# Ordering of the duplicate-row copies on the SP queue and the deviation-count wait of the last two batches' normalisation in the second MoE stage

A Trainium2 kernel in raw Bass, reviewed for correctness before it was run.

## The reference

~~~python
import numpy as np
import jax
import jax.numpy as jnp
def _softmax(x, axis=-1):
    return jax.nn.softmax(x, axis=axis)
def _gelu(x):
    return jax.nn.gelu(x, approximate=True)
def _silu(x):
    return jax.nn.silu(x)
def _sigmoid(x):
    return jax.nn.sigmoid(x)
def _layernorm(x, axis=-1, eps=1e-05):
    m = jnp.mean(x, axis=axis, keepdims=True)
    v = jnp.var(x, axis=axis, keepdims=True)
    return (x - m) / jnp.sqrt(v + eps)
def _scatter_add(tgt, idx, src, axis=0):
    return tgt.at[idx].add(src)
def _segment_sum(src, seg, n):
    return jax.ops.segment_sum(src, seg, n)
kernel_name = 'mk_macaron_d1_jaxref_r8_c78214'
def setup_inputs(seed: int=0):
    np.random.seed(seed)
    _w = jnp.asarray
    def _L0_attn_setup():
        import jax, jax.numpy as jnp
        import numpy as np
        import math
        DIM = 128
        NUM_HEADS = 8
        HEAD_DIM = DIM // NUM_HEADS // 2
        DEPTH = 6
        LAMBDA_INIT = 0.8 - 0.6 * math.exp(-0.3 * DEPTH)
        EPS = 1e-05
        key = jax.random.key(seed)
        ks = jax.random.split(key, 10)
        B, S = (2, 256)
        x = jax.random.normal(ks[0], (B, S, DIM), dtype=jnp.float32)
        sc = DIM ** (-0.5)
        Wq = jax.random.normal(ks[1], (DIM, DIM), dtype=jnp.float32) * sc
        Wk = jax.random.normal(ks[2], (DIM, DIM), dtype=jnp.float32) * sc
        Wv = jax.random.normal(ks[3], (DIM, DIM), dtype=jnp.float32) * sc
        Wo = jax.random.normal(ks[4], (DIM, DIM), dtype=jnp.float32) * sc
        lq1 = jax.random.normal(ks[5], (HEAD_DIM,), dtype=jnp.float32) * 0.1
        lk1 = jax.random.normal(ks[6], (HEAD_DIM,), dtype=jnp.float32) * 0.1
        lq2 = jax.random.normal(ks[7], (HEAD_DIM,), dtype=jnp.float32) * 0.1
        lk2 = jax.random.normal(ks[8], (HEAD_DIM,), dtype=jnp.float32) * 0.1
        return {'x': x, 'Wq': Wq, 'Wk': Wk, 'Wv': Wv, 'Wo': Wo, 'lq1': lq1, 'lk1': lk1, 'lq2': lq2, 'lk2': lk2}
    _L0_attn_in = _L0_attn_setup()
    def _L0_ffn_setup():
        import jax, jax.numpy as jnp
        import numpy as np
        E = 8
        K = 2
        D = 128
        F = 512
        EPS = 1e-05
        def _layernorm(h, g, b):
            mu = h.mean(axis=-1, keepdims=True)
            var = ((h - mu) ** 2).mean(axis=-1, keepdims=True)
            return (h - mu) * jax.lax.rsqrt(var + EPS) * g[:, None, :] + b[:, None, :]
        key = jax.random.key(seed)
        ks = jax.random.split(key, 8)
        B, S = (2, 256)
        x = jax.random.normal(ks[0], (B, S, D), dtype=jnp.float32)
        Wr = jax.random.normal(ks[1], (D, E), dtype=jnp.float32) / np.sqrt(D)
        br = jnp.zeros((E,), dtype=jnp.float32)
        W1 = jax.random.normal(ks[2], (E, D, F), dtype=jnp.float32) / np.sqrt(D)
        b1 = jnp.zeros((E, F), dtype=jnp.float32)
        g1 = jnp.ones((E, F), dtype=jnp.float32)
        be1 = jnp.zeros((E, F), dtype=jnp.float32)
        W2 = jax.random.normal(ks[3], (E, F, D), dtype=jnp.float32) / np.sqrt(F)
        b2 = jnp.zeros((E, D), dtype=jnp.float32)
        g2 = jnp.ones((E, D), dtype=jnp.float32)
        be2 = jnp.zeros((E, D), dtype=jnp.float32)
        return {'x': x, 'Wr': Wr, 'br': br, 'W1': W1, 'b1': b1, 'g1': g1, 'be1': be1, 'W2': W2, 'b2': b2, 'g2': g2, 'be2': be2}
    _L0_ffn_in = _L0_ffn_setup()
    _d = {'L0_attn_x': _L0_attn_in['x'], 'L0_attn_Wq': _L0_attn_in['Wq'], 'L0_attn_Wk': _L0_attn_in['Wk'], 'L0_attn_Wv': _L0_attn_in['Wv'], 'L0_attn_Wo': _L0_attn_in['Wo'], 'L0_attn_lq1': _L0_attn_in['lq1'], 'L0_attn_lk1': _L0_attn_in['lk1'], 'L0_attn_lq2': _L0_attn_in['lq2'], 'L0_attn_lk2': _L0_attn_in['lk2'], 'L0_ffn_Wr': _L0_ffn_in['Wr'], 'L0_ffn_br': _L0_ffn_in['br'], 'L0_ffn_W1': _L0_ffn_in['W1'], 'L0_ffn_b1': _L0_ffn_in['b1'], 'L0_ffn_g1': _L0_ffn_in['g1'], 'L0_ffn_be1': _L0_ffn_in['be1'], 'L0_ffn_W2': _L0_ffn_in['W2'], 'L0_ffn_b2': _L0_ffn_in['b2'], 'L0_ffn_g2': _L0_ffn_in['g2'], 'L0_ffn_be2': _L0_ffn_in['be2']}
    _x0 = _d['L0_attn_x']
    _d['L0_attn_x'] = jax.random.normal(jax.random.fold_in(jax.random.key(seed), 1), (8, 256, 128), dtype=_x0.dtype)
    del _x0
    return _d
def reference(L0_attn_x, L0_attn_Wq, L0_attn_Wk, L0_attn_Wv, L0_attn_Wo, L0_attn_lq1, L0_attn_lk1, L0_attn_lq2, L0_attn_lk2, L0_ffn_Wr, L0_ffn_br, L0_ffn_W1, L0_ffn_b1, L0_ffn_g1, L0_ffn_be1, L0_ffn_W2, L0_ffn_b2, L0_ffn_g2, L0_ffn_be2):
    def _L0_attn_ref(x, Wq, Wk, Wv, Wo, lq1, lk1, lq2, lk2):
        import jax, jax.numpy as jnp
        import numpy as np
        import math
        DIM = 128
        NUM_HEADS = 8
        HEAD_DIM = DIM // NUM_HEADS // 2
        DEPTH = 6
        LAMBDA_INIT = 0.8 - 0.6 * math.exp(-0.3 * DEPTH)
        EPS = 1e-05
        B, S, D = x.shape
        H, hd = (NUM_HEADS, HEAD_DIM)
        scaling = hd ** (-0.5)
        q = (x @ Wq.T).reshape(B, S, 2 * H, hd).transpose(0, 2, 1, 3) * scaling
        k = (x @ Wk.T).reshape(B, S, 2 * H, hd).transpose(0, 2, 1, 3)
        v = (x @ Wv.T).reshape(B, S, H, 2 * hd).transpose(0, 2, 1, 3)
        scores = jnp.einsum('bhqd,bhkd->bhqk', q, k)
        scores = jnp.nan_to_num(scores)
        causal = jnp.triu(jnp.full((S, S), -jnp.inf, dtype=scores.dtype), 1)
        attn = jax.nn.softmax(scores + causal, axis=-1)
        lam1 = jnp.exp(jnp.sum(lq1 * lk1))
        lam2 = jnp.exp(jnp.sum(lq2 * lk2))
        lam = lam1 - lam2 + LAMBDA_INIT
        attn = attn.reshape(B, H, 2, S, S)
        w = attn[:, :, 0] - lam * attn[:, :, 1]
        o = jnp.einsum('bhqk,bhkd->bhqd', w, v)
        o = o * jax.lax.rsqrt(jnp.mean(o * o, axis=-1, keepdims=True) + EPS)
        o = o * (1.0 - LAMBDA_INIT)
        o = o.transpose(0, 2, 1, 3).reshape(B, S, H * 2 * hd)
        return o @ Wo.T
    def _L0_ffn_ref(x, Wr, br, W1, b1, g1, be1, W2, b2, g2, be2):
        import jax, jax.numpy as jnp
        import numpy as np
        E = 8
        K = 2
        D = 128
        F = 512
        EPS = 1e-05
        def _layernorm(h, g, b):
            mu = h.mean(axis=-1, keepdims=True)
            var = ((h - mu) ** 2).mean(axis=-1, keepdims=True)
            return (h - mu) * jax.lax.rsqrt(var + EPS) * g[:, None, :] + b[:, None, :]
        B, S, _ = x.shape
        xt = x.reshape(-1, D)
        logits = xt @ Wr + br
        p = jax.nn.softmax(logits, axis=-1)
        probs, idx = jax.lax.top_k(p, K)
        probs = probs / probs.sum(axis=-1, keepdims=True)
        h = jnp.einsum('td,edf->etf', xt, W1) + b1[:, None, :]
        h = _layernorm(jax.nn.relu(h), g1, be1)
        y = jnp.einsum('etf,efd->etd', h, W2) + b2[:, None, :]
        y = _layernorm(jax.nn.relu(y), g2, be2)
        gate = (jax.nn.one_hot(idx, E, dtype=x.dtype) * probs[..., None]).sum(axis=1)
        out = jnp.einsum('te,etd->td', gate, y)
        return out.reshape(B, S, D)
    x = L0_attn_x
    x = x + 0.5 * _L0_ffn_ref(_layernorm(x, axis=-1), L0_ffn_Wr, L0_ffn_br, L0_ffn_W1, L0_ffn_b1, L0_ffn_g1, L0_ffn_be1, L0_ffn_W2, L0_ffn_b2, L0_ffn_g2, L0_ffn_be2)
    x = x + _L0_attn_ref(_layernorm(x, axis=-1), L0_attn_Wq, L0_attn_Wk, L0_attn_Wv, L0_attn_Wo, L0_attn_lq1, L0_attn_lk1, L0_attn_lq2, L0_attn_lk2)
    x = x + 0.5 * _L0_ffn_ref(_layernorm(x, axis=-1), L0_ffn_Wr, L0_ffn_br, L0_ffn_W1, L0_ffn_b1, L0_ffn_g1, L0_ffn_be1, L0_ffn_W2, L0_ffn_b2, L0_ffn_g2, L0_ffn_be2)
    return x
_drawn_inputs = setup_inputs
def setup_inputs(seed=0):
    import zlib
    import numpy as np
    out = dict(_drawn_inputs(seed))
    spreads = {'L0_ffn_br': (0.0, 0.1),
     'L0_ffn_b1': (0.0, 0.1),
     'L0_ffn_g1': (1.0, 0.2),
     'L0_ffn_be1': (0.0, 0.1),
     'L0_ffn_b2': (0.0, 0.1),
     'L0_ffn_g2': (1.0, 0.2),
     'L0_ffn_be2': (0.0, 0.1)}
    factors = {'L0_attn_lq1': 3.871, 'L0_attn_lk1': 3.058}
    for name, (base, spread) in spreads.items():
        noise = np.random.default_rng([zlib.crc32(name.encode()), seed]).standard_normal(out[name].shape)
        drawn = base * np.exp(spread * noise) if base else spread * noise
        out[name] = jnp.asarray(drawn.astype(out[name].dtype))
    for name, factor in factors.items():
        out[name] = (out[name] * factor).astype(out[name].dtype)
    return out
~~~

## The kernel before

This version failed with a semaphore race:

~~~text
SemaphoreRace: Pool (I-1300) waits for semaphore $162 f1_xnst >= 176, which can be met by SP (I-128) (incremented it to 176) and also by SP (I-132) (incremented it to 208): on hardware the wait may pass after either.
~~~

Parts that the change does not touch are left out, as marked.

~~~python
from contextlib import ExitStack
import math
import concourse.bass as bass
from concourse import mybir
F32 = mybir.dt.float32
BF16 = mybir.dt.bfloat16
I32 = mybir.dt.int32
U32 = mybir.dt.uint32
ALU = mybir.AluOpType
ACT = mybir.ActivationFunctionType
X = mybir.AxisListType.X
P = 128
BATCH, SEQ, DIM = 8, 256, 128
TOK = BATCH * SEQ
TT = TOK // P
NE, TOPK, FF = 8, 2, 512
FC = FF // P
SLOT_TILES = TOPK * TOK // P + NE - 1
PAIRS = (SLOT_TILES + 1) // 2
EPS = 1e-5
BIG = 3.0e38
HEADS, HD, SUB = 8, 8, 16
VD = DIM // HEADS
SLOTS, MAXSLOT = 8, 6
LAMBDA_INIT = 0.8 - 0.6 * math.exp(-0.3 * 6)
GUARD = 2.0 ** 60
A_STEPS, B_STEPS, D_STEPS = 8, 3, 5
PACK = 8
YBASE = TOPK * TT
YRING = 4
ROW = DIM + 1
HALF = TT // 2
NOWHERE = 16384.0
# ... lines 34 to 56 left out
def build(nc, x, Wq, Wk, Wv, Wo, lq1, lk1, lq2, lk2, Wr, br, W1, b1, g1, be1, W2, b2, g2, be2, out, stages=("f1", "at", "f2")):
    with ExitStack() as ctx:
        def sb(name, shape, dt=F32):
            return ctx.enter_context(nc.sbuf_tensor(name, shape, dt))
        def sem(name):
            return ctx.enter_context(nc.semaphore(name))
        banks = ctx.enter_context(nc.psum_tensor("bank", [P, 8, 512], F32))
        bank = [banks[:, i, :] for i in range(8)]
        quad = banks[:, 3:7, :]
        xn_dram = nc.dram_tensor("xn_scratch", [TOK, DIM], F32).ap()
        y_dram = nc.dram_tensor("y_scratch", [YBASE + TOPK * TOK + 40 * P, DIM], F32).ap()
        xr_dram = nc.dram_tensor("xr_scratch", [NE * TOK + (NE - 1) * P, ROW], F32).ap()
# ... lines 69 to 201 left out
        wrow = early[:, 5120:5120 + 4 * DIM].rearrange("p (j d) -> p j d", j=4)
        wqkvo = sb("wqkvo", [P, 4, DIM])
        lam_in = sb("lam_in", [P, 4, HD])
        lam_p = sb("lam_p", [P, 2, HD])
        lam_s = sb("lam_s", [P, 2])
        lam_e = sb("lam_e", [P, 2])
        neg_lam = sb("neg_lam", [P, 1])
        ast = sb("ast", [P, 2, 6])
        amv = sb("amv", [P, 2, 2])
        ave = sb("ave", [P, 2])
        ars = sb("ars", [P, 2])
        axT = sb("axT", [P, 2 * P])
        cmat = hT[:, 0, 1, 0:P]
        qk = hT[:, 0, 0, :].rearrange("p (a u d) -> p a u d", a=2, u=2)
        part = hT[:, 1].bitcast(BF16).rearrange("p j f -> p (j f)")[:, 0:3 * 4 * DIM].rearrange("p (j w e) -> p j w e", j=3, w=2)
        q6 = sb("q6", [P, 2 * SUB, SLOTS, HD], BF16)
        k6 = sb("k6", [P, 2 * SUB, SLOTS, HD], BF16)
        vaug = sb("vaug", [P, 2, 2, HEADS, 32])
        oTs = turned_o[:, 0:2 * 2 * 2 * P].rearrange("p (s a e) -> p s a e", s=2, a=2)
        kT = wide16[:].rearrange("p (u g e) -> p u g e", u=2, g=HEADS)
        qT = wide32[:].bitcast(BF16).rearrange("p (u g e) -> p u g e", u=2, g=HEADS)
        mxT = sb("mxT", [P, 3 * P], BF16)
        sel = sb("sel", [P, HEADS], BF16)
        sel2 = sb("sel2", [P, 2, HEADS])
        mx = sb("mx", [P, 2 * SUB])
        mpart = sb("mpart", [P, 2, P], BF16)
        diag8 = early[:, 0:TT * P].rearrange("p (t k e) -> p t k e", k=TOPK, e=P)
        yk_last = early[:, TT * P:].rearrange("p (t k e) -> p t k e", k=TOPK, e=P)
        prob = early[:].rearrange("p (g s e) -> p g s e", g=HEADS, s=2)
        rsum = sb("rsum", [P, 2, SUB])
        ow = sb("ow", [P, 2, SUB, VD])
        od = sb("od", [P, 2, HEADS, VD])
        osq = turned_o[:, 2 * 2 * 2 * P:].rearrange("p (u a e) -> p u a e", u=2, a=HEADS)
        oms = sb("oms", [P, 2 * HEADS])
        orr = sb("orr", [P, 2 * HEADS])
        vnew = sb("vnew", [P, 2, DIM])
        oT = sb("oT", [P, 2 * P])
        a_names = ("wT wTc lam lame var rs xn xTp xTc proj qkv vc kcopy kTp kTc qTp qTc s smax mparts mTp mTc "
                   "st prob o oTv ot ow msq rms onorm oTp oTc res x2 vaug astep bstep dstep").split()
        A = {n: sem(f"at_{n}") for n in a_names}
        names = {"f1": "xnst oh slotp", "f2": "base pos sc"}
        common = ("mv sd xn xnTp xnTc lgp top gexp picked rankp slot eid "
                  "xg0 xg1 xg2 xg3 xTp xTc h relu bn mv1 sq1 hTp hTc A ya mv2 sq2 yz yf yst0 yst1 "
                  "dest yld0 yld1 pcomb comb lstep gsum gTp gTc be2 be2a")
        sems = {k: {n: sem(f"{k}_{n}") for n in f"{names[k]} {common}".split()} for k in stages if k != "at"}
        block = ctx.enter_context(nc.Block())
        N_IDENT, N_REP, N_EPS, N_MASK, N_CENTER, N_ROWS, NCONST = 1, 2, 3, 5, 6, 12, 16
        NMASK, NBIAS = 18, 10
        ROWS = 16 * 2 * TOPK
        EMPTIED = 16 + 16 * (NE + 1)
        def landed(b):
            return (b // 2 + b % 2) * ROWS
        def first_row(t, k):
            u = TOPK * t + k
            return sems["f1"][f"xg{u}"], 16 * len(range(u, SLOT_TILES, 4)) + 16
        def loads(b):
            ring = (sems["f2"]["yld0"], sems["f2"]["yld1"], sems["f1"]["dest"], s_ld_w2)
            return ring[b % 4], 16 * (b // 4 + 1) + (16 if b % 4 == 3 else 0)
        def moe_sync(sp, S, first):
            if first:
                sp.wait_ge(S["xn"], TT)
                sp.dma_start(xn_dram.rearrange("(p t) d -> p t d", p=P), xn).then_inc(S["xnst"], 16)
            if first:
                for p in range(PAIRS):
                    k = min(2, SLOT_TILES - 2 * p)
                    sp.wait_ge(S["yf"], p + 1)
                    sp.dma_start(y_dram[2 * p * P:(2 * p + k) * P, :].rearrange("(j p) d -> p j d", p=P), yo[:, p % 2, 0:k, :]
                                 ).then_inc(S[f"yst{p % 2}"], 16)
                    if p % 2 == 1 and p // 2 <= NE:
                        empty_rows(sp, sems["f2"], p // 2)
                return
            for d in range(BATCH - 2):
                second_copies(sp, S, d)
            sp.wait_ge(S["slot"], 1)
            sp.wait_ge(S["sc"], 16 * TOPK * TT)
            for n in range(SLOT_TILES):
                p = n // 2
                v = sp.value_load(addr[0:1, n:n + 1], min_val=0, max_val=(NE * TT + NE - 2) * P)
                if p >= 2:
                    sp.wait_ge(S["xTp"], p - 1)
                    sp.wait_ge(S["dest"], p - 1)
                sp.dma_start(xgw[:, n % 4, :], xr_dram[bass.ds(v, P), :]).then_inc(S[f"xg{n % 4}"], 16)
            sp.wait_ge(S["yst0"], 16 * PAIRS)
            sp.wait_ge(S["yst1"], 16 * (SLOT_TILES - PAIRS))
            rows_y = y_dram[YBASE:YBASE + TOPK * TOK, :].rearrange("(p a) d -> p a d", p=P)
            for b in LOAD_ORDER:
                loaded, full = loads(b)
                if b >= 4:
                    sp.wait_ge(loaded, full - 16)
                sp.dma_start(yk_last[:, 2 * b:2 * b + 2].rearrange("p t k d -> p (t k) d"), rows_y[:, 4 * b:4 * b + 4, :]).then_inc(loaded, 16)
            for b in STORE_ORDER:
                sp.wait_ge(S["comb"], COMBINED[b])
                sp.dma_start(out[b].rearrange("(u p) d -> p u d", p=P), xs[:, 2 * b:2 * b + 2, :]).then_inc(s_out, 16)
        def empty_rows(sp, S, e):
            sp.wait_ge(S["base"], 2)
            n = TT if e < NE else NE - 1
            sp.dma_start(xr_dram[e * TOK:e * TOK + n * P, :].rearrange("(p c) w -> p (c w)", p=P), row_buf[1][:, 0:n * ROW]
                         ).then_inc(sems["f1"]["xnst"], 16)
        def second_copies(sp, S, d):
            sp.wait_ge(S["xn"], 2 * d + 2)
            r = rows_of[d // 4][:, 2 * (d % 4):2 * (d % 4) + 2, :, 0:DIM]
            sp.dma_start(r[:, :, 1, :], r[:, :, 0, :]).then_inc(sems["f1"]["xnst"], 16)
        def row_numbers(pool, half):
            return pool.iota(rows_of[half][:, :, :, DIM], pattern=[[TOPK, HALF], [1, TOPK]], base=YBASE + TOPK * HALF * half,
                             channel_multiplier=TOPK * TT, allow_small_or_imprecise_dtypes=True)
        def scatter(pool, S, t):
            pool.wait_ge(S["pos"], 2 * (t // 2) + 2)
            pool.wait_ge(S["xn"], t + 1)
            if t == 0:
                pool.wait_ge(sems["f1"]["xnst"], EMPTIED)
            if t == HALF:
                pool.wait_ge(S["base"], 6)
            for k in range(TOPK):
                if k and t < 12:
                    pool.wait_ge(sems["f1"]["xnst"], EMPTIED + 16 * (t // 2 + 1))
                c = k * TT + t
                pool.indirect_dma_start(out=xr_dram, out_offset=bass.IndirectOffsetOnAxis(ap=slot2[:, c:c + 1], axis=0),
                                        in_=rows_of[t // HALF][:, t % HALF, k, :], in_offset=None).then_inc(S["sc"], 16)
        def moe_gpsimd(pool, S, first):
            if not first:
                scatter(pool, S, 12)
                pool.wait_ge(S["lgp"], BATCH)
                for t in (13, 14, 15):
                    scatter(pool, S, t)
                tiles = [range(min(2, SLOT_TILES - 2 * p)) for p in range(PAIRS)]
                pool.wait_ge(S["base"], 3)
                def numbers(p):
                    for j in tiles[p]:
                        pool.wait_ge(S[f"xg{2 * (p % 2) + j}"], 16 * (p // 2 + 1))
                    for j in tiles[p]:
                        n = 2 * p + j
                        last = pool.tensor_scalar(dest_u[:, n:n + 1], xgw[:, n % 4, DIM:ROW], spare[:, n:n + 1], None, ALU.min)
                    last.then_inc(S["dest"], 1)
                for p in range(4):
                    numbers(p)
                for p in range(PAIRS):
                    pool.wait_ge(S["dest"], p + 1)
                    pool.wait_ge(S["yf"], p + 1)
                    for j in tiles[p]:
                        pool.indirect_dma_start(out=y_dram, out_offset=bass.IndirectOffsetOnAxis(ap=dest_u[:, 2 * p + j:2 * p + j + 1], axis=0),
                                                in_=yo[:, p % 2, j, :], in_offset=None).then_inc(S[f"yst{p % 2}"], 16)
                    if p + 4 < PAIRS:
                        numbers(p + 4)
                return
            pool.wait_ge(S["xnst"], 16)
            pool.wait_ge(S["slot"], 1)
            def gather(n, u):
                pool.indirect_dma_start(out=xg[:, u, :], out_offset=None, in_=xn_dram,
                                        in_offset=bass.IndirectOffsetOnAxis(ap=slot_u[:, n:n + 1], axis=0)
                                        ).then_inc(S[f"xg{u}"], 16)
            tiles = [range(min(2, SLOT_TILES - 2 * p)) for p in range(PAIRS)]
            for n in range(4):
                gather(n, n)
            for p in range(2, 4):
                pool.wait_ge(S["xTp"], p - 1)
                for j in tiles[p]:
                    gather(2 * p + j, 2 * (p % 2) + j)
            F = sems["f2"]
            pool.wait_ge(s_colc, 2 + NE)
            pool.memset(row_buf[1][:], 0.0).then_inc(F["base"], 1)
            pool.wait_ge(F["base"], 1)
            pool.memset(row_buf[1][:].rearrange("p (c w) -> p c w", w=ROW)[:, :, DIM], NOWHERE).then_inc(F["base"], 1)
            pool.iota(spare, pattern=[[P, 40]], base=YBASE + TOPK * TOK, channel_multiplier=1,
                      allow_small_or_imprecise_dtypes=True).then_inc(F["base"], 1)
            for p in range(PAIRS - 4):
                pool.wait_ge(S["xTp"], p + 3)
                for j in tiles[p + 4]:
                    gather(2 * p + 8 + j, 2 * (p % 2) + j)
            row_numbers(pool, 0).then_inc(F["base"], 1)
            pool.tensor_scalar(picks[:, 0, 0, :], lo_iota[:, 0:NE], float(TT), None, ALU.mult).then_inc(F["base"], 1)
            bias_rows(pool)
            pool.wait_ge(S["xnst"], EMPTIED)
            row_numbers(pool, 1).then_inc(F["base"], 1)
        def bias_rows(pool):
            st = Steps(pool, s_mask, NMASK)
            left, parts = lg[:, 0, :], picked
            st(pool.tensor_copy(parts[:, 0, :], brb[:]))
            st(pool.tensor_tensor(left, brb[:], parts[:, 0, :], ALU.subtract))
            st(pool.tensor_copy(parts[:, 1, :], left))
            st(pool.tensor_tensor(left, left, parts[:, 1, :], ALU.subtract))
            st(pool.tensor_copy(parts[:, 2, :], left))
            for j in range(3):
                st(pool.tensor_scalar(parts[:, j, :], parts[:, j, :], ident[:, j:j + 1], None, ALU.mult))
            st(pool.tensor_tensor(parts[:, 3, :], parts[:, 0, :], parts[:, 1, :], ALU.add))
            st(pool.tensor_tensor(parts[:, 3, :], parts[:, 3, :], parts[:, 2, :], ALU.add))
        def turned_rows(act, S, g, first):
            act.wait_ge(S["xnTp"], g + 1)
            if g == 3:
                act.wait_ge(S["lgp"], 1)
            act.copy(turned_slot(g), turn_bank(g)[:].rearrange("p (a b) -> p a b", a=4)).then_inc(S["xnTc"], 1)
        def routing_banks(d):
            rows_at, small = {BATCH - 2: (3, 4), BATCH - 1: (2, 1)}.get(d, (0, 1))
            small = bank[small]
            return bank[rows_at][:, 0:2 * P], small[:, 0:2 * NE], small[:, 2 * NE:4 * NE]
        def turned_batch(act, S, d):
            act.wait_ge(S["xnTp"], d + 1)
            if d >= 2:
                act.wait_ge(S["lgp"], d - 1)
            act.copy(xnT[:, d % 2, 0:2, :], routing_banks(d)[0].rearrange("p (a b) -> p a b", a=2)).then_inc(S["xnTc"], 1)
        def turn_batch(pe, S, d):
            pe.wait_ge(S["xn"], 2 * d + 2)
# ... lines 403 to 473 left out
        def deviations(act, S, g, n=2):
            a, b = n * g, n * g + n
            act.wait_ge(S["mv"], b)
            act.activation(sdev[:, a:b], mv[:, a:b, 1], ACT.Sqrt, bias=eps_c[:]).then_inc(S["sd"], 1)
        def moe_scalar(act, S, first):
            if first:
# ... lines 480 to 712 left out
            pe.wait_ge(S["gTc"], 1)
            pe.wait_ge(s_mixed, 3)
            turn_h(0, 0)
            turn_x(2, 1, 0)
            pe.wait_ge(s_w2c, 2)
            hidden(1, 1, e[2:4])
            pe.wait_ge(s_mixed, 4)
            second(0, 0, e[0:2])
            body(1, 0, 1, e[2:])
            with pe.Fori(1, PAIRS // 2 - 2) as i:
                e = experts(pe, eid, i * 4, 6)
                for u in range(2):
                    body(i * 2 + u, i, u, e[2 * u:])
            left = [min(2, max(0, SLOT_TILES - 2 * p)) for p in range(PAIRS + 2)]
            e = experts(pe, eid, 2 * PAIRS - 8, 7)
            pe.wait_ge(s_be2x, 3)
            for n in range(PAIRS - 4, PAIRS):
                if n == PAIRS - 1:
                    shared_bias(0)
                body(n, n // 2, n % 2, e[2 * (n - PAIRS + 4):], kx=left[n + 2], kh=left[n + 1], k=left[n])
            for q in range(1, 4):
                shared_bias(q)
            if not first:
                keep_warm(35, 6)
                combine_tensor(pe, S)
        BE2_BANKS = (1, 2, 4, 0)
        def row_stats(dve, S, a, b):
            for t in range(a, b):
                dve.bn_stats(stats[:, t, :], xs[:, t, :]).then_inc(S["lstep"], 1)
            for t in range(a, b):
                dve.wait_ge(S["lstep"], t + 1)
                dve.bn_aggr(mv[:, t, :], stats[:, t, :]).then_inc(S["mv"], 1)
        def row_norm(dve, S, step, a, b, n):
            dve.wait_ge(S["sd"], n)
            step(dve.reciprocal(rstd[:, a:b], sdev[:, a:b]))
            for t in range(a, b):
                dve.tensor_scalar(xn[:, t, :], xs[:, t, :], mv[:, t, 0:1], rstd[:, t:t + 1],
                                  ALU.subtract, ALU.mult).then_inc(S["xn"], 1)
        def moe_vector(dve, S, step, first):
            if first:
                dve.wait_ge(s_ld_x, 16)
            if not first:
                row_stats(dve, S, TT - 2, TT)
                late_norm(dve, S, step, BATCH - 1)
                batch_best(dve, S, step, BATCH - 1)
                batch_places(dve, S, step, BATCH - 1)
                batch_marks(dve, S, step, BATCH - 1)
                batch_slots(dve, S, BATCH - 1)
                tile_table(dve, S, step)
            else:
                first_routing(dve, S, step)
            gates(dve, S, step)
            if first:
                dve.wait_ge(A["lame"], 1)
                step(dve.tensor_tensor(neg_lam[:], lam_e[:, 1:2], lam_e[:, 0:1], ALU.subtract))
                step(dve.tensor_scalar(neg_lam[:], neg_lam[:], -LAMBDA_INIT, None, ALU.add))
                center_weights(dve, step)
            expert_loop_vector(dve, S, first)
        def pack_experts(dve, S, step):
            step(dve.tensor_scalar(eidf[:], eidf[:], float(NE - 1), None, ALU.min))
            src = eidf[:, PACK - 1:PACK + 39]
            for j in range(PACK - 2, -1, -1):
                dst = eid if j == 0 else epk[:, j % 2]
                ins = dve.scalar_tensor_tensor(dst[:], src, float(NE), eidf[:, j:j + 40], ALU.mult, ALU.add)
                if j:
                    step(ins)
                src = dst
            ins.then_inc(S["eid"], 1)
        def tile_table(dve, S, step):
            one = lambda v: v[0:1]
            dve.tensor_tensor(mw[:], best8[:, :, 1], best8[:, :, 0], ALU.subtract).then_inc(S["top"], 1)
            dve.wait_ge(S["rankp"], BATCH + 1)
            step(dve.tensor_scalar(one(ntile_i), bank[5][0:1, 0:NE], float(P - 1), None, ALU.add))
            step(dve.tensor_scalar(one(ntile_i), one(ntile_i), 7, None, ALU.arith_shift_right))
            step(dve.tensor_tensor(one(ntile), one(ntile_i), picks[0:1, 0, 0, :], ALU.subtract))
            step(dve.tensor_tensor(one(tri), one(e_lt), ntile[0:1, None, :].to_broadcast([1, NE, NE]), ALU.mult))
            step(dve.tensor_reduce(one(start), one(tri), X, ALU.add))
            step(dve.tensor_tensor(one(end), one(start), one(ntile), ALU.add))
            shape = [1, 48, NE]
            step(dve.tensor_tensor(ecmp[:], tile_iota[0:1, :, None].to_broadcast(shape), end[0:1, None, :].to_broadcast(shape), ALU.is_ge))
            step(dve.tensor_reduce(eidf[:], ecmp[:], X, ALU.add))
            step(dve.tensor_tensor(ecmp[:], ecmp[:], end[0:1, None, :].to_broadcast(shape), ALU.mult))
            flat = lg[0:1].rearrange("p a b -> p (a b)")
            begun, at = flat[:, 0:48], flat[:, 48:96]
            step(dve.tensor_reduce(begun, ecmp[:], X, ALU.max))
            step(dve.scalar_tensor_tensor(at, eidf[:], float(TT), begun, ALU.mult, ALU.subtract))
            step(dve.tensor_tensor(at, at, tile_iota[0:1, :], ALU.add))
            dve.tensor_scalar(addr[:], at[:, 0:40], float(P), None, ALU.mult).then_inc(S["slot"], 1)
            pack_experts(dve, S, step)
        def gates(dve, S, step):
            dve.wait_ge(S["gexp"], 1)
            step(dve.tensor_scalar(m12[:, 0, :], gden[:], 2.0, 2.0, ALU.mult, ALU.add))
            step(dve.reciprocal(gate[:, 0, :], m12[:, 0, :]))
            step(dve.tensor_tensor(gate[:, 1, :], gate[:, 0, :], gden[:], ALU.mult))
            for k in range(TOPK):
                step(dve.tensor_tensor(gmix[:, k], oh[:, k], gate[:, k, :, None].to_broadcast([P, TT, NE]), ALU.mult))
            dve.tensor_tensor(gsum[:], gmix[:, 0].rearrange("p t a -> p (t a)"), gmix[:, 1].rearrange("p t a -> p (t a)"),
                              ALU.add).then_inc(S["gsum"], 1)
        def late_norm(dve, S, step, d):
            a, b = 2 * d, 2 * d + 2
            dve.wait_ge(S["sd"], BATCH - 2 + d)
            step(dve.reciprocal(rstd[:, a:b], sdev[:, a:b]))
            for t in range(a, b):
                dve.tensor_scalar(rows_of[1][:, t % HALF, :, 0:DIM], xs[:, t, None, :].to_broadcast([P, TOPK, DIM]), mv[:, t, 0:1],
                                  rstd[:, t:t + 1], ALU.subtract, ALU.mult).then_inc(S["xn"], 1)
        def first_routing(dve, S, step):
            row_stats(dve, S, 0, 4)
            for g in range(1, 4):
                row_stats(dve, S, 4 * g, 4 * g + 4)
                row_norm(dve, S, step, 4 * g - 4, 4 * g, g)
            row_norm(dve, S, step, 12, TT, 4)
            dve.wait_ge(s_brb, 16)
            dve.wait_ge(s_const, NCONST)
            def choose(h):
                dve.wait_ge(S["lgp"], 2 * h + 2)
                sl = slice(8 * h, 8 * h + 8)
                step(dve.tensor_tensor(lg[:, sl], logit_bank(h)[:, 8 * h * NE:8 * (h + 1) * NE].rearrange("p (a b) -> p a b", b=NE),
                                       brb[:, None, :].to_broadcast([P, 8, NE]), ALU.add))
                for k in range(TOPK):
                    src = lg if k == 0 else lg2
                    step(dve.tensor_reduce(m12[:, k, sl], src[:, sl], X, ALU.max))
                    step(dve.tensor_tensor(eq[:, sl], src[:, sl], m12[:, k, sl, None].to_broadcast([P, 8, NE]), ALU.is_equal))
                    step(dve.tensor_tensor(eq[:, sl], eq[:, sl], first_w[:, None, :].to_broadcast([P, 8, NE]), ALU.mult))
                    step(dve.tensor_reduce(mw[:, sl], eq[:, sl], X, ALU.max))
                    step(dve.tensor_tensor(oh[:, k, sl], eq[:, sl], mw[:, sl, None].to_broadcast([P, 8, NE]), ALU.is_equal))
                    if k == 0:
                        step(dve.scalar_tensor_tensor(lg2[:, sl], oh[:, 0, sl], -BIG, lg[:, sl], ALU.mult, ALU.add))
            choose(0)
            choose(1)
            dve.tensor_tensor(picked[:], oh[:, 0], oh[:, 1], ALU.add).then_inc(S["picked"], 1)
            dve.tensor_tensor(mw[:], m12[:, 1, :], m12[:, 0, :], ALU.subtract).then_inc(S["top"], 1)
            dve.wait_ge(S["rankp"], 1)
            step(dve.tensor_scalar(ntile_i[:], bank[4][:, 0:NE], float(P - 1), None, ALU.add))
            step(dve.tensor_scalar(ntile_i[:], ntile_i[:], 7, None, ALU.arith_shift_right))
            step(dve.tensor_copy(ntile[:], ntile_i[:]))
            step(dve.tensor_tensor(tri[:], e_lt[:], ntile[:, None, :].to_broadcast([P, NE, NE]), ALU.mult))
            step(dve.tensor_reduce(start[:], tri[:], X, ALU.add))
            step(dve.scalar_tensor_tensor(rank[:], start[:, None, :].to_broadcast([P, TT, NE]), float(P),
                                          bank[3][:, 0:TT * NE].rearrange("p (a b) -> p a b", b=NE), ALU.mult, ALU.add))
            step(dve.tensor_tensor(gmix[:], oh[:], rank[:, None].to_broadcast([P, TOPK, TT, NE]), ALU.mult))
            step(dve.tensor_reduce(posf[:].rearrange("p (k t) -> p k t", k=TOPK), gmix[:], X, ALU.add))
            step(dve.tensor_copy(posi[:], posf[:]))
            step(dve.tensor_scalar(hi_i[:], posi[:], 7, None, ALU.logical_shift_right))
            step(dve.tensor_copy(hi_f[:], hi_i[:]))
            step(dve.scalar_tensor_tensor(lo_f[:], hi_f[:], -float(P), posf[:], ALU.mult, ALU.add))
            v4 = [P, P, 2, 8]
            for q in range(2):
                c = slice(16 * q, 16 * q + 16)
                lo4, hi4, tc4 = (v[:, c].rearrange("p (a b) -> p a b", b=8) for v in (lo_f, hi_f, tcol16))
                w4 = [P, 40, 2, 8]
                oh4 = oh_hi[:, :, :, c].rearrange("p s e (a b) -> p s e a b", b=8)
                step(dve.tensor_tensor(oh_lo[:, :, c].rearrange("p e (a b) -> p e a b", b=8), lo4[:, None].to_broadcast(v4),
                                       iota_rep[:, :, None, :].to_broadcast(v4), ALU.is_equal))
                step(dve.tensor_tensor(oh4[:, 1], hi4[:, None].to_broadcast(w4), iota_rep[:, 0:40, None, :].to_broadcast(w4), ALU.is_equal))
                step(dve.tensor_tensor(oh4[:, 0], oh4[:, 1], tc4[:, None].to_broadcast(w4), ALU.mult))
                dve.tensor_scalar(oh_hi[:, 1, :, c], oh_hi[:, 1, :, c], row_id[:], None, ALU.mult).then_inc(S["oh"], 1)
            step(dve.tensor_tensor(end[:], start[:], ntile[:], ALU.add))
            step(dve.tensor_tensor(ecmp[:], tile_iota[0:1, :, None].to_broadcast([1, 48, NE]),
                                   end[0:1, None, :].to_broadcast([1, 48, NE]), ALU.is_ge))
            step(dve.tensor_reduce(eidf[:], ecmp[:], X, ALU.add))
            dve.wait_ge(s_ld_a, 80)
            step(dve.tensor_tensor(lam_p[:], lam_in[:, 0:4:2, :], lam_in[:, 1:4:2, :], ALU.mult))
            dve.tensor_reduce(lam_s[:], lam_p[:], X, ALU.add).then_inc(A["lam"], 1)
            dve.wait_ge(S["slotp"], 1)
            step(dve.tensor_copy(slot_t[:], bank[5][:, 0:40]))
            step(dve.scalar_tensor_tensor(slot_f[:], bank[5][:, 40:80], float(YBASE), slot_t[:], ALU.mult, ALU.add))
            step(dve.tensor_scalar(slot_i[:], slot_f[:], float(TOPK * TOK - YBASE), None, ALU.add))
            dve.tensor_scalar(slot_u[:], slot_i[:], TOPK * TOK - 1, 1, ALU.bitwise_and, ALU.logical_shift_right).then_inc(S["slot"], 1)
            pack_experts(dve, S, step)
        def expert_loop_vector(dve, S, first):
            ls = LoopSteps(dve, S["lstep"])
            PER = 4
            def stats1(m, u, k=2):
                dve.wait_ge(S["relu"], m + 1)
                if not (isinstance(m, int) and m < 2):
                    dve.wait_ge(S["sq1"], m - 1)
                for j in range(k):
                    last = dve.bn_stats(st1[:, u, j, :], hh[:, u, j, :])
                last.then_inc(S["bn"], 1)
            def moments1(m, u, k=2):
                dve.wait_ge(S["bn"], m + 1)
                dve.memset(hold[:, 0:1], 0.0)
                for j in range(k):
                    last = dve.bn_aggr(mv1[:, u, j, :], st1[:, u, j, :])
                last.then_inc(S["mv1"], 1)
            def y_part(m, u, es):
                k = len(es)
                ls.start(m * PER + TT)
                dve.wait_ge(S["sq1"], m + 1)
                ls(dve.reciprocal(r1[:, u, 0:k], sd1[:, u, 0:k]))
                dve.wait_ge(S["A"], m + 1)
                for j, e in enumerate(es):
                    last = dve.scalar_tensor_tensor(yy[:, u, j, :], bank[7][:, j * DIM:(j + 1) * DIM], r1[:, u, j:j + 1],
                                                    b2p[:, bass.ds(e * DIM, DIM)], ALU.mult, ALU.add)
                last.then_inc(S["ya"], 1)
                dve.wait_ge(S["ya"], m + 1)
                ls(dve.tensor_scalar(yy[:, u, 0:k, :], yy[:, u, 0:k, :], 0.0, None, ALU.max))
                for j in range(k):
                    last = dve.bn_stats(st2[:, u, j, :], yy[:, u, j, :])
                last.then_inc(S["lstep"], 1)
                dve.wait_ge(S["lstep"], m * PER + TT + 3)
# ... lines 914 to 956 left out
        PE_BATCHES = (2, 3, 6, 7)
        COMBINED = (4, 8, 13, 13, 12, 17, 18, 18)
        LOAD_ORDER, STORE_ORDER = (0, 2, 1, 3, 4, 6, 5, 7), (0, 1, 4, 2, 3, 5, 6, 7)
        def diag_at(t):
            return t // 8 * 4 + t % 4
        def gate_diagonals(eng, tiles):
            eng.wait_ge(sems["f2"]["gsum"], 1)
            for t in tiles:
                for k in range(TOPK):
# ... lines 966 to 1006 left out
        def att_gpsimd(pool, S):
# ... lines 1008 to 1033 left out
            F = sems["f2"]
            def batch_norm(d):
                a, b = 2 * d, 2 * d + 2
                pool.wait_ge(F["mv"], b)
                pool.tensor_scalar(sdev[:, a:b], mv[:, a:b, 1], EPS, None, ALU.add).then_inc(F["sd"], 1)
                pool.wait_ge(F["sd"], b - 1)
                pool.tensor_tensor(rstd[:, a:b], sdev[:, a:b], neg_half[:, 0:2], ALU.pow).then_inc(F["sd"], 1)
                pool.wait_ge(F["sd"], b)
                for t in range(a, b):
                    pool.tensor_scalar(rows_of[t // HALF][:, t % HALF, 0, 0:DIM], xs[:, t, :], mv[:, t, 0:1], rstd[:, t:t + 1],
# ... lines 1044 to 1047 left out
            for t in range(BATCH + 3):
                A_, B_, C_, D_ = stages_of(t)
# ... lines 1050 to 1085 left out
        SCATTERED = ({7: (2,), 8: (5,), 9: (8,), 10: (11,)}, {6: (0, 1), 7: (3, 4), 8: (6, 7), 9: (9, 10)})
        def att_scalar(act):
# ... lines 1088 to 1092 left out
            def turn(t, par):
                A_, B_, C_, D_ = stages_of(t)
# ... lines 1095 to 1111 left out
                F = sems["f2"]
# ... lines 1113 to 1199 left out
        def att_tensor(pe):
# ... lines 1201 to 1203 left out
            F = sems["f2"]
            pe.wait_ge(sems["f1"]["ya"], PAIRS)
            pe.wait_ge(s_mask, NMASK)
            pe.wait_ge(s_ld_a, 80)
# ... lines 1208 to 1217 left out
            def turn(t, par):
                A_, B_, C_, D_ = stages_of(t)
# ... lines 1220 to 1360 left out
        def att_vector(dve, step):
            a_step, b_step, d_step = (LoopSteps(dve, A[n]) for n in ("astep", "bstep", "dstep"))
            def early_combine(b):
                S = sems["f1"]
# ... lines 1365 to 1376 left out
            F = sems["f2"]
            dve.wait_ge(sems["f1"]["be2a"], 4)
            early_combine(0)
            def statistics(a):
# ... lines 1381 to 1463 left out
            def turn(t, par):
                A_, B_, C_, D_ = stages_of(t)
# ... lines 1466 to 1469 left out
                if A_:
                    dve.wait_ge(sems["f1"]["comb"], t + 1)
                    statistics(t)
                routed = t - 4 if t >= 4 else None
# ... lines 1474 to 1573 left out
        def _(sp):
# ... lines 1575 to 1585 left out
            for j, w in enumerate((Wq, Wk, Wv, Wo)):
                sp.dma_start(wrow[:, j, :], w).then_inc(s_ld_a, 16)
            for k in sems:
                moe_sync(sp, sems[k], k == list(sems)[0])
            sp.wait_ge(s_out, 16 * BATCH)
        @block.gpsimd
        def _(pool):
# ... lines 1593 to 1631 left out
            bias_parts(pool, st)
            pool.wait_ge(sems["f1"]["xn"], TT)
            for j, w in enumerate((lq1, lk1, lq2, lk2)):
                pool.dma_start(lam_in[:, j, :], w.rearrange("(o a) -> o a", o=1).to_broadcast([P, HD])).then_inc(s_lam, 16)
# ... lines 1636 to 1649 left out
            pool.memset(gpad[:, 0:1], 0.0).then_inc(s_ld_a, 16)
            moe_gpsimd(pool, sems["f1"], True)
            att_gpsimd(pool, sems["f1"])
            moe_gpsimd(pool, sems["f2"], False)
        @block.scalar
        def _(act):
            act.wait_ge(s_const, N_EPS)
            for k in stages:
                att_scalar(act) if k == "at" else moe_scalar(act, sems[k], k == stages[0])
        @block.tensor
        def _(pe):
# ... lines 1661 to 1663 left out
            for n, k in enumerate(stages):
                att_tensor(pe) if k == "at" else moe_tensor(pe, sems[k], n == 0)
        @block.vector
        def _(dve):
            step = Steps(dve, s_dve)
            step(dve.memset(row_buf[1][:, 0:NE * FF // 2], 0.0))
            moe_vector(dve, sems["f1"], step, True)
            att_vector(dve, step)
            moe_vector(dve, sems["f2"], step, False)
            combine_vector(dve, sems["f2"])
_INS = ['L0_attn_x', 'L0_attn_Wq', 'L0_attn_Wk', 'L0_attn_Wv', 'L0_attn_Wo', 'L0_attn_lq1', 'L0_attn_lk1',
        'L0_attn_lq2', 'L0_attn_lk2', 'L0_ffn_Wr', 'L0_ffn_br', 'L0_ffn_W1', 'L0_ffn_b1', 'L0_ffn_g1',
        'L0_ffn_be1', 'L0_ffn_W2', 'L0_ffn_b2', 'L0_ffn_g2', 'L0_ffn_be2']
STAGES = ("f1", "at", "f2")
def kernel(**inputs):
# ... lines 1679 to 1684 left out
    for name in _INS:
        a = _np.ascontiguousarray(inputs[name])
        arrays[f"in_{name}_dram"] = a
        args.append(nc.dram_tensor(f"in_{name}_dram", a.shape, _mybir.dt.from_np(a.dtype), kind="ExternalInput").ap())
    args.append(nc.dram_tensor("out_0_dram", (BATCH, SEQ, DIM), F32, kind="ExternalOutput").ap())
# ... lines 1690 to 1693 left out
~~~

## The change

The second MoE stage scatters two copies of every normalised row into expert order. For the first six batches Pool writes the first copy and SP duplicates it by DMA, counting on `xnst`, so each duplicate now waits for the previous one to land and every `xnst` value that Pool awaits from 176 to 256 names one DMA. For the last two batches DVE writes both copies itself from a ScalarE square root. Its wait on `sd` is restated as Pool's two counts for each of six batches plus one count per late batch.

~~~diff
--- before.py
+++ after.py
@@ -298,8 +298,9 @@
             sp.dma_start(xr_dram[e * TOK:e * TOK + n * P, :].rearrange("(p c) w -> p (c w)", p=P), row_buf[1][:, 0:n * ROW]
                          ).then_inc(sems["f1"]["xnst"], 16)
         def second_copies(sp, S, d):
             sp.wait_ge(S["xn"], 2 * d + 2)
+            sp.wait_ge(sems["f1"]["xnst"], EMPTIED + 16 * d)
             r = rows_of[d // 4][:, 2 * (d % 4):2 * (d % 4) + 2, :, 0:DIM]
             sp.dma_start(r[:, :, 1, :], r[:, :, 0, :]).then_inc(sems["f1"]["xnst"], 16)
         def row_numbers(pool, half):
             return pool.iota(rows_of[half][:, :, :, DIM], pattern=[[TOPK, HALF], [1, TOPK]], base=YBASE + TOPK * HALF * half,
@@ -809,9 +810,9 @@
             dve.tensor_tensor(gsum[:], gmix[:, 0].rearrange("p t a -> p (t a)"), gmix[:, 1].rearrange("p t a -> p (t a)"),
                               ALU.add).then_inc(S["gsum"], 1)
         def late_norm(dve, S, step, d):
             a, b = 2 * d, 2 * d + 2
-            dve.wait_ge(S["sd"], BATCH - 2 + d)
+            dve.wait_ge(S["sd"], 2 * (BATCH - 2) + d - 5)
             step(dve.reciprocal(rstd[:, a:b], sdev[:, a:b]))
             for t in range(a, b):
                 dve.tensor_scalar(rows_of[1][:, t % HALF, :, 0:DIM], xs[:, t, None, :].to_broadcast([P, TOPK, DIM]), mv[:, t, 0:1],
                                   rstd[:, t:t + 1], ALU.subtract, ALU.mult).then_inc(S["xn"], 1)
~~~

## The check

The check is the build for the chip, then a run in the instruction-level simulator with its race detector on. The run must end, and the outputs must be finite and agree with the reference within bounds. The ways it can end:

A. it passes
B. a data race: two accesses to the same memory (SBUF, PSUM or DRAM) that nothing orders, a PSUM bank conflict among them
C. a semaphore race: a wait that different increments can meet, or an increment or clear that is not ordered with a wait and can change what the wait sees
D. deadlock or hang: instructions wait on each other for ever, whether the build finds the cycle, the simulator stops, or the run times out
E. NaN or inf turns up in an output or on the way
F. wrong values: finite, but they differ from the reference by more than the check allows
G. a read of memory that was never written or still holds another tile's data, or an access out of bounds
H. the build refuses the kernel: no space, an operand or instruction that the hardware rules do not allow, or a check of the builder such as low-precision accumulation
I. the chip stops the program with an error

## The review, before the run

**`xnst`, the reported semaphore.**
- In f1, SP adds 16 for the `xn_dram` store. `empty_rows` then runs for odd p with `p // 2 <= NE`. SLOT_TILES = 39 and PAIRS = 20, so that is p = 1, 3, …, 17: nine DMAs. The total is 16 + 144 = 160 = EMPTIED.
- The six copies bring it to 176, 192, 208, 224, 240 and 256.
- Before the change, copies 0 to 2 could be in flight together, so Pool's wait for 176 had several candidates.
- Now copy d sits behind `sp.wait_ge(sems["f1"]["xnst"], EMPTIED + 16 * d)`. Copy 0 needs all ten earlier DMAs, and copy d needs copy d-1 in full, so 160 + 16(d+1) is reachable only through copy d.
- Pool waits `EMPTIED + 16 * (t // 2 + 1)` for t < 12. Tiles 2d and 2d+1 therefore wait for copy d, and the last value is 256. This matches.
- Pool's f1 wait for 16 stays unambiguous. `empty_rows` waits `base >= 2`, and Pool raises `base` only after that wait.
- A wait for 160 needs every one of the ten DMAs, so their mutual order does not matter.

**Deadlock from the new wait.** SP waits only for its own DMAs already issued, and nothing Pool must do sits between. No cycle is added.

**`sd`, the second edit.**
- `batch_norm(d)` increments twice, and its own waits are `b - 1` and `b` with b = 2d+2. Six batches give 12.
- That Pool does exactly batches 0 to 5 agrees with `range(BATCH - 2)` around the call of `second_copies`, with `t < 12` in `scatter`, and with `late_norm` writing both copies.
- `deviations` adds one per call, so batch 6 should be 13 and batch 7 should be 14. The new expression, 12 + d - 5, gives 13 and 14.
- The old one gave 12 and 13, which released DVE before the ScalarE result for its own batch.
- If ScalarE made fewer than two late calls, the wait for 14 would hang. Those calls are not shown, but the layout implies two.

**Mixed producers on `sd` and `xn`.**
- Pool's wait for `sd >= 12` could be met by ScalarE's count for batch 6 only if that ran early. It waits `mv >= 14`.
- DVE should produce those statistics after routing batch 5. That routing needs `lgp`, hence PE's `turn_batch`, hence `xn >= 12`, which comes after both of Pool's `sd` counts.
- The same chain puts DVE's `xn` counts 13 to 16 after Pool's 12.
- Part of this lies in omitted turn code. It is the place that deserves the least trust.

**Row buffers.**
- A row buffer holds 16 × 129 = 2064 elements, enough for 8 tiles × 2 copies × 129.
- Batches 4 and 5 overwrite `row_buf[1]` only after Pool's EMPTIED wait. SP now waits for EMPTIED too.
- Each copy reads slot 0 after `xn >= 2d+2` and writes slot 1 only. Column DIM belongs to `row_numbers` and is disjoint.
- `base` reaches 6 with `row_numbers(pool, 1)`, which `scatter` awaits at t = HALF.
- `row_numbers(pool, 0)` is not awaited directly in `scatter`. It should be covered through `pos`, since it precedes the `picks` count on Pool.

**Scatter, load and store counts.**
- `sc` totals 16 × 32 = 512 before any read of `xr_dram`.
- Each `xg` ring entry is reloaded only after `xTp` and `dest` reach p-1. `numbers(3)` needs `xTp >= 2`, which does not depend on the y scatters.
- f2 `yst0` receives 20 × 16 = 320 and `yst1` 19 × 16. Both match SP's waits.

**Numerics.** Neither edit changes arithmetic. With the corrected wait, `late_norm` reads a finished `sdev`.

**Remaining risk.** The earlier run stopped at the first scatters, so the later scatters, the late batches and the table built from them may never have run in this form.

Chances: A 0.63, B 0.10, C 0.11, D 0.06, E 0.01, F 0.05, G 0.02, H 0.01, I 0.01.

Forecast: A.

## The result

The version passed the check.

## Why

**Duplicate copies on `xnst`.** This is the place the earlier run decides. It failed with Pool's wait for 176, "which can be met by SP (I-128) (incremented it to 176) and also by SP (I-132) (incremented it to 208)".

By count, f1 leaves `xnst` at 160. The `xn_dram` store gives 16, and nine `empty_rows` DMAs (p = 1, 3, …, 17) give 144, which equals `EMPTIED`. Values 176 and 208 are therefore the levels after the first and third copies. Before the change a copy waited only for `xn`, so several could be in flight on one semaphore.

The new line `sp.wait_ge(sems["f1"]["xnst"], EMPTIED + 16 * d)` holds copy d until copy d-1 has given its full count. Level 160 + 16(d+1) is then reachable only through copy d. Pool's wait before the second scatter, `EMPTIED + 16 * (t // 2 + 1)`, asks for exactly that level for tiles 2d and 2d+1, up to 256.

For d = 0 the added wait asks for nothing new in value. Pool passes `pool.wait_ge(S["xnst"], EMPTIED)` at the end of its f1 part, before `att_gpsimd` normalises batch 0. The waits of copies 1 to 5 do the work.

Slips that would break it (not run):
- `16 * (d - 1)` lets copies 0 and 1 fly together, and the wait for 176 is ambiguous again.
- `16 * (d + 1)` makes SP wait for 176 before issuing the only DMA that raises it. SP would hang, and Pool's scatter behind it.

The chain adds no cycle. The added wait asks only for DMAs that SP has already issued, and in the code shown Pool's `xn` counts do not depend on a later copy. The run ended, which agrees.

**Late batches on `sd`.** `batch_norm` increments `sd` twice and waits for `b - 1` and `b`, so batches 0 to 5 give 12. `deviations` adds one per call. The new wait, `2 * (BATCH - 2) + d - 5`, gives 13 and 14. The run ended, so 14 was reached.

The old expression gave 12 and 13. Level 12 is met by Pool's last count for batch 5, and 13 by the first count after it. Neither proves that ScalarE wrote the `sdev` columns DVE is about to read. Those columns were also written in f1, so an early read could find old finite numbers. An off-by-one upward would ask for 14 already at batch 6 and hang (not run).

**Other orderings.** `scatter` waits for `base` 6 at `t == HALF`, which covers `row_numbers(pool, 1)`. SP waits for `sc` at 512, which is 32 scatters of 16, before reading `xr_dram`. The f2 totals of 320 and 304 on `yst0` and `yst1` match SP's waits. No report came from the detector on any of them.

**Not settled.** The two edits were never run apart. The `xnst` edit answers the printed report, since the `sd` edit touches neither that semaphore nor its waits. What the old `sd` wait would have done is not run. The late `deviations` calls lie in omitted code, so their number rests on the layout and on the run having ended.

## On a chip

The Trainium skill's page "DMA: Bandwidth & Descriptors" says DMA engines finish independently, and that two DMAs in flight sharing one semaphore can let a wait pass before the earlier one has landed; the chain removes that case among the six copies. Nothing shown ran on a chip, so the timing of the DMAs there and the cost of issuing the copies one after another are open.

## The review in hindsight

The review was right. The deciding step was to count `xnst` to 160 and then show that "160 + 16(d+1) is reachable only through copy d", matched against Pool's waits tile by tile. It also rederived `sd` as 12 + 1 + 1 instead of trusting the new expression, and it named the mixed producers on `sd` and `xn` as the least certain place.

One statement is too strong. The old wait "released DVE before the ScalarE result for its own batch" should read that it could release DVE so early; no run shows it happening. The review's "SP now waits for EMPTIED too" is true, but for copy 0 it adds nothing in value: Pool's own EMPTIED wait, ahead of `att_gpsimd` in code order, had already secured that level.

## What to carry to other kernels

When several DMAs count on one semaphore and a consumer waits for a level between them, see that no later DMA can count on it before the DMAs up to that level have given their full count, for example by holding each DMA until the previous one has given its full count or by giving each its own semaphore. Check that the level each issuer waits for is the one left by its predecessor: one step lower lets two fly together, one step higher waits for itself. When two engines feed one counter, add up the increments per producer again and see that the awaited level needs the very increment that follows the data.
